# A change to a kernel

A Trainium2 kernel in Tile. Each change is traced through the code before it is run; then its result is given, and at the end why.

## The inputs

From the reference program:

~~~python
kernel_name = 'mk_gnn_resnorm_d1_gnn_r8_98109c'
_drawn_inputs = setup_inputs
def setup_inputs(seed: int=0):
    np.random.seed(seed)
    _w = jnp.asarray
    def _rec_inputs():
        import jax
        import jax.numpy as jnp
        _gk = jax.random.key(seed)
        x = -8.776e-05 + 1 * jax.random.normal(jax.random.fold_in(_gk, 1), (12500, 128), jnp.float32)
        src = jax.random.randint(jax.random.fold_in(_gk, 2), (400000,), 0, 12500, jnp.int32)
        dst = jnp.minimum((12500 * jax.random.uniform(jax.random.fold_in(_gk, 3), (400000,)) ** 2.0).astype(jnp.int32), 99999)
        _o = jnp.argsort(dst, stable=True)
        src = src[_o]
        dst = dst[_o]
        edge_weight = jax.random.uniform(jax.random.fold_in(_gk, 12), (400000,), jnp.float32, 0.0, 12)
        return (x, src, dst, edge_weight)
    x, src, dst, edge_weight = _rec_inputs()
    def _L0_gnn_setup():
        import jax, jax.numpy as jnp
        import numpy as np
        import math
        N_ATOMS = 5000
        HIDDEN = 128
        NUM_RBF = 50
        CUTOFF = 10.0
        N_EDGES = 80000
        key = jax.random.key(seed)
        ks = jax.random.split(key, 12)
        s = lambda fan_in: 1.0 / np.sqrt(fan_in)
        inp = {'h': jax.random.normal(ks[0], (N_ATOMS, HIDDEN), dtype=jnp.float32), 'edge_index': jax.random.randint(ks[1], (2, N_EDGES), 0, N_ATOMS, dtype=jnp.int64), 'distances': jax.random.uniform(ks[2], (N_EDGES,), dtype=jnp.float32) * 12.0, 'fw1': jax.random.uniform(ks[3], (NUM_RBF, HIDDEN), jnp.float32, -s(NUM_RBF), s(NUM_RBF)), 'fb1': jnp.zeros((HIDDEN,), jnp.float32), 'fw2': jax.random.uniform(ks[4], (HIDDEN, HIDDEN), jnp.float32, -s(HIDDEN), s(HIDDEN)), 'fb2': jnp.zeros((HIDDEN,), jnp.float32), 'pw': jax.random.uniform(ks[5], (HIDDEN, HIDDEN), jnp.float32, -s(HIDDEN), s(HIDDEN)), 'pb': jnp.zeros((HIDDEN,), jnp.float32), 'mw1': jax.random.uniform(ks[6], (HIDDEN, HIDDEN), jnp.float32, -s(HIDDEN), s(HIDDEN)), 'mb1': jnp.zeros((HIDDEN,), jnp.float32), 'mw2': jax.random.uniform(ks[7], (HIDDEN, HIDDEN), jnp.float32, -s(HIDDEN), s(HIDDEN)), 'mb2': jnp.zeros((HIDDEN,), jnp.float32)}
        return inp
    _L0_gnn_all = _L0_gnn_setup()
    _L0_gnn_in = {k: v for k, v in _L0_gnn_all.items() if k in ('fw1', 'fb1', 'fw2', 'fb2', 'pw', 'pb', 'mw1', 'mb1', 'mw2', 'mb2')}
    del _L0_gnn_all
    return {'x': x, 'src': src, 'dst': dst, 'edge_weight': edge_weight, 'L0_gnn_fw1': _L0_gnn_in['fw1'], 'L0_gnn_fb1': _L0_gnn_in['fb1'], 'L0_gnn_fw2': _L0_gnn_in['fw2'], 'L0_gnn_fb2': _L0_gnn_in['fb2'], 'L0_gnn_pw': _L0_gnn_in['pw'], 'L0_gnn_pb': _L0_gnn_in['pb'], 'L0_gnn_mw1': _L0_gnn_in['mw1'], 'L0_gnn_mb1': _L0_gnn_in['mb1'], 'L0_gnn_mw2': _L0_gnn_in['mw2'], 'L0_gnn_mb2': _L0_gnn_in['mb2']}
def setup_inputs(seed=0):
    import zlib
    import numpy as np
    out = dict(_drawn_inputs(seed))
    spreads = {'L0_gnn_fb1': (0.0, 0.8),
     'L0_gnn_fb2': (0.0, 0.346),
     'L0_gnn_pb': (0.0, 0.432),
     'L0_gnn_mb1': (0.0, 0.512),
     'L0_gnn_mb2': (0.0, 0.1)}
    factors = {'edge_weight': 4.688, 'L0_gnn_fw1': 8.0, 'L0_gnn_fw2': 7.36, 'L0_gnn_pw': 3.245}
    for name, (base, spread) in spreads.items():
        noise = np.random.default_rng([zlib.crc32(name.encode()), seed]).standard_normal(out[name].shape)
        drawn = base * np.exp(spread * noise) if base else spread * noise
        out[name] = jnp.asarray(drawn.astype(out[name].dtype))
    for name, factor in factors.items():
        out[name] = (out[name] * factor).astype(out[name].dtype)
    return out
~~~

## The kernel

This version passes the check below. Parts that the changes do not touch are left out, as marked.

~~~python
import math
from contextlib import ExitStack
import concourse.bass as bass
import concourse.tile as tile
from concourse import mybir
from concourse.bass import ds
from concourse.masks import make_identity
from concourse._compat import with_exitstack
F32 = mybir.dt.float32
BF16 = mybir.dt.bfloat16
I32 = mybir.dt.int32
AF = mybir.ActivationFunctionType
OP = mybir.AluOpType
AX = mybir.AxisListType
PSUM = bass.MemoryType.PSUM
DRAM = bass.MemoryType.DRAM
P = 128
CUTOFF = 10.0
NUM_RBF = 50
KR = NUM_RBF + 1
LN_EPS = 1e-5
W = 128
QT = 4
QE = QT * P
WS = 500
# ... lines 26 to 42 stand in the diff
PACK_US = 1.5
DONE = (0.162, 4.9)
TAIL = {84: 4, 88: 3, 91: 2, 93: 3, 96: 2}
NODES = 70
@with_exitstack
def kernel_body(
    ctx: ExitStack,
    tc: tile.TileContext,
    x: bass.AP,
    src: bass.AP,
    dst: bass.AP,
# ... lines 54 to 60 left out
    mw1: bass.AP,
    mb1: bass.AP,
    mw2: bass.AP,
    mb2: bass.AP,
    out: bass.AP,
):
    nc = tc.nc
    N, H = x.shape
    E = src.shape[0]
    R_MAX = max(ROWS)
    NT = -(-N // P)
# ... lines 72 to 78 stand in the diff
    width = CUTOFF / NUM_RBF * 0.5
    keep = ctx.enter_context(tc.tile_pool(name="keep", bufs=1))
    dram = ctx.enter_context(tc.tile_pool(name="dram", bufs=1, space=DRAM))
    work = ctx.enter_context(tc.tile_pool(name="work", bufs=2))
    ps = ctx.enter_context(tc.tile_pool(name="ps", bufs=2, space=PSUM))
    x_sb = {}
    def load_x(t0, n=None):
        t = work.tile([P, 4, H], F32, name="x4", bufs=8)
        node_dma(t0, t, x, False, n)
        x_sb[t0] = t
    def rows(t0, n=None):
        n = n or TAIL.get(t0, 4)
        return [min(P, N - t * P) for t in range(t0, min(t0 + n, NT))]
# ... lines 92 to 100 stand in the diff
    def load_rows(c):
        raw[c] = []
        for name, ap, dt in (("r_d", edge_weight, I32), ("r_dst", dst, I32), ("r_src", src, I32)):
            t = work.tile([P, R_MAX], dt, name=name, bufs=2)[:, :ROWS[c]]
            v = ap[P * sum(ROWS[:c]):P * sum(ROWS[:c + 1])].rearrange("(r l) -> r l", r=P)
            nc.sync.dma_start(t, v if ap is not edge_weight else v.bitcast(I32))
            raw[c].append(t)
    order = ctx.enter_context(tc.manual_schedule())
    ident = keep.tile([P, P], F32, name="ident")
    make_identity(nc, ident)
    iota_i = keep.tile([P, WS], I32, name="iota_i")
    nc.gpsimd.iota(iota_i, pattern=[[1, WS]], base=0, channel_multiplier=0)
    part_i = keep.tile([P, 1], I32, name="part_i")
# ... lines 114 to 123 stand in the diff
                eng.dma_start(v[:, w0:w0 + n], zero_i[:, :n])
    clear_packed(0, nc.gpsimd)
    aggT = keep.tile([P, N], F32, name="aggT")
    to_clear = [(n0, min(n0 + WS, N)) for n0 in range(0, N, WS)]
    def clear(pieces=1, to=N):
        while pieces and to_clear and to_clear[0][0] < to:
            a, b = to_clear.pop(0)
            nc.scalar.activation(aggT[:, a:b], iota_n[:, :b - a], AF.Copy, scale=0.0)
# ... lines 132 to 134 left out
    def load(name, shape, ap, eng=nc.sync):
        t = keep.tile(shape, F32, name=name)
        eng.dma_start(t, ap)
        return t
    def load_bias(name, ap, eng=nc.sync):
        return load(name + "_f", [96, H], row(ap).to_broadcast([96, H]), eng)
# ... lines 141 to 147 stand in the diff
    fw2_sb, mw1_sb, mw2_sb = (keep.tile([H, H], F32, name=k)
                              for k in ("fw2_sb", "mw1_sb", "mw2_sb"))
    loads = [(w1_sb[p0 + a:p0 + b], ap) for p0 in (0, 64)
             for a, b, ap in ((0, NUM_RBF, fw1), (NUM_RBF, KR, row(fb1)))]
    loads += [(fb2_f, row(fb2).to_broadcast([96, H])), (fw2_sb, fw2)]
    loads_later = [(mb1_f, row(mb1).to_broadcast([96, H])), (mb2_f, row(mb2).to_broadcast([96, H])),
                   (mw1_sb, mw1), (mw2_sb, mw2)]
    eps = keep.tile([P, 1], F32, name="eps")
    nc.vector.memset(eps, LN_EPS)
    half_pi = keep.tile([P, 1], F32, name="half_pi")
    nc.vector.memset(half_pi, math.pi / 2)
    warm = keep.tile([P, 1], F32, name="warm")
    nc.scalar.copy(warm, half_pi)
    ones = keep.tile([P, P], F32, name="ones")
    nc.vector.memset(ones, 1.0)
    ones_b = keep.tile([96, QE], BF16, name="ones_b")
    nc.vector.memset(ones_b, 1.0)
    bias_b = {}
# ... lines 166 to 174 stand in the diff
    part_f = keep.tile([P, 1], F32, name="part_f")
    nc.vector.tensor_copy(part_f, part_i)
    even = keep.tile([64, 64], F32, name="even")
    nc.vector.tensor_copy(even.rearrange("p (m t) -> p m t", t=2),
# ... lines 179 to 192 stand in the diff
        nc.vector.tensor_scalar(k_f, part_f, 64.0, -64.0, op0=OP.is_ge, op1=OP.mult)
        nc.vector.tensor_add(k_f, k_f, part_f)
        nc.vector.tensor_scalar(rbf_scale, k_f, float(NUM_RBF), None, op0=OP.is_lt)
        nc.vector.tensor_scalar(rbf_bias, k_f, -CUTOFF / (NUM_RBF - 1), rbf_scale,
                                op0=OP.mult, op1=OP.mult)
    def part_of(name, t, k, less=True):
        p = keep.tile([96, H], BF16, name=f"{name}_p{k}")
        nc.scalar.copy(p, t)
# ... lines 201 to 207 stand in the diff
            nc.tensor.matmul(to[:m, a:a + c, :], ones_b[:, :m], bias_b[:, :c, :], start=True,
                             stop=False)
            for k in range(a, a + c):
                nc.tensor.matmul(to[:m, k, :], lT[:, k * P:k * P + m], w, start=False,
                                 stop=(k == a + c - 1))
    srci = keep.tile([P, NP, 2], I32, name="srci")
    cut = keep.tile([P, NP, 2], F32, name="cut")
    dl = keep.tile([P, NP, 2], F32, name="dl")
    base_i = keep.tile([1, NP], I32, name="base_i")
    cnt = keep.tile([P, NC_], F32, name="cnt")
    span = keep.tile([P, NC_], F32, name="span")
    run = keep.tile([P, 1], F32, name="run")
    bad_i = keep.tile([1, 3], I32, name="bad_i")
    late_f = keep.tile([P, NC_], F32, name="late_f")
    nc.vector.memset(late_f, 0.0)
    lim = keep.tile([64, NC_], F32, name="lim")
    def limits():
        for c in range(NC_):
            nc.vector.tensor_scalar(lim[:, c:c + 1], part_f[:64], float(2 * QB[c] - DONE[1]), 0.0,
                                    op0=OP.add, op1=OP.max)
        nc.vector.scalar_tensor_tensor(lim, lim, DONE[0], lim, op0=OP.mult, op1=OP.mult)
# ... lines 229 to 231 left out
    near_d = dram.tile([NP, 2 * P], F32, name="near_d")
    free = [ps.tile([P, 512], F32, name=f"bank{k}", bufs=1) for k in range(4)]
    held = []
    def bank():
        while not free:
            go_on(held[0])
        return free.pop(0)
    def twice_silu(ph, s, t):
        nc.scalar.activation(t, ph, AF.Tanh, scale=0.5)
# ... lines 241 to 248 left out
        nc.scalar.activation(to, to, AF.Sin, bias=half_pi[:to.shape[0]], scale=-math.pi / CUTOFF)
    LB = RB + SB
    def one(n):
        return 0.14 + 0.00112 * n
    def two_a_cycle(n):
        return 0.13 + 0.0006 * n
    clock = [4.2]
    pool = [0.0]
    there_at = {}
    summed = {}
    awake = [0.0] * NC_
    known = [0]
# ... lines 261 to 273 stand in the diff
        R, CAP = ROWS[c], CAPS[c]
        bits = (R - 1).bit_length()
        def rowed(dt, name, n=R, bufs=1):
# ... lines 277 to 283 stand in the diff
        nc.vector.tensor_scalar(drop, r_d.bitcast(F32), CUTOFF, None, op0=OP.is_gt)
        yield two_a_cycle(R) + 0.1
        gone = rowed(F32, "gone")
        nc.vector.tensor_tensor_scan(gone, drop, drop, 0.0, op0=OP.add, op1=OP.max)
        yield one(2 * R)
        nc.vector.tensor_scalar(cnt[:, c:c + 1], gone[:, R - 1:R], -1.0, float(R),
                                op0=OP.mult, op1=OP.add)
        step = rowed(I32, "step")
        nc.vector.scalar_tensor_tensor(step, drop, 0.0, gone, op0=OP.is_equal, op1=OP.mult)
# ... lines 293 to 304 stand in the diff
        relc = rowed(F32, "drop")
        nc.vector.tensor_scalar(relc, rel, -127.5, None, op0=OP.add)
        yield two_a_cycle(R)
        nc.vector.tensor_reduce(span[:, c:c + 1], relc, AX.X, OP.max, apply_absolute_value=True)
        yield one(R)
        nodes = rowed(I32, "nodes", bufs=2)
        nc.vector.scalar_tensor_tensor(nodes, rel, SB, r_src, op0=OP.logical_shift_left,
                                       op1=OP.bitwise_or)
        yield one(R)
        nc.vector.scalar_tensor_tensor(nodes, step, LB, nodes, op0=OP.logical_shift_left,
                                       op1=OP.bitwise_or)
# ... lines 316 to 394 stand in the diff
        part = paired(I32, "part")
        nc.vector.tensor_scalar(part, two, SB, (1 << SB) - 1, op0=OP.logical_shift_right,
                                op1=OP.bitwise_and)
        f_src = paired(F32, "f_src")
        if c == NC_ - 1:
            spread = paired(F32, "f_cut")
            nc.vector.scalar_tensor_tensor(spread, two, float(1 << 2 * SB), iota_n[:np_, :256],
                                           op0=OP.is_lt, op1=OP.mult)
            nc.vector.tensor_add(f_src, part, spread)
            nc.vector.tensor_scalar(f_src, f_src, float(N - 1), None, op0=OP.min)
# ... lines 405 to 414 left out
        def later():
            if c > 1:
                awake[c] = clock[0] + 5.0
            return 0.0 if c > 1 else 0.5
        def to_places(f, to):
            t, tp = turned()
            for j in range(2):
                nc.tensor.transpose(tp[:, j, :np_], f[:, j * P:(j + 1) * P], ident[:np_, :np_])
            yield later()
            nc.vector.tensor_copy(to[:, p0:p0 + np_, :].rearrange("p r j -> p j r"),
                                  tp[:, :, :np_])
# ... lines 426 to 433 stand in the diff
        part = paired(I32, "part")
        nc.vector.tensor_scalar(part, two, (1 << SB) - 1, None, op0=OP.bitwise_and)
        base = work.tile([64, 1], F32, name="base")[:np_]
        nc.vector.tensor_scalar(base, part[:, 0:1], float((CLEARED if c <= CLEAR_C else N) - W),
                                None, op0=OP.min)
        yield 0.6
        if c < WIDE_C:
            t, tp = turned()
            nc.tensor.matmul(tp[:np_, 0, 0:1], even[:np_, :np_], base, start=True, stop=True)
            yield later()
            base = work.tile([64, 1], F32, name="base")[:np_]
            nc.vector.tensor_copy(base, tp[:np_, 0, 0:1])
            back(t)
            yield 0.7
        f_dl = paired(F32, "f_dl")
        nc.vector.tensor_scalar(f_dl, part, base, None, op0=OP.subtract)
        yield from to_places(f_dl, dl)
        t, tp = turned()
        nc.tensor.matmul(tp[0:1, 0, :np_], base, ident[:np_, :np_], start=True, stop=True)
        yield later()
        nc.vector.tensor_copy(base_i[:, p0:p0 + np_], tp[0:1, 0, :np_])
        back(t)
# ... lines 456 to 463 stand in the diff
        nc.scalar.activation(f_cut, f_cut, AF.Sin, scale=math.pi / (2 * CUTOFF))
        nc.scalar.activation(f_cut, f_cut, AF.Square)
        nc.vector.tensor_reduce(low[:np_, c:c + 1], length.bitcast(F32), AX.X, OP.min)
        yield 1.0
        inside = paired(F32, "inside")
        nc.vector.scalar_tensor_tensor(inside, f_dl, 0.0, mark, op0=OP.is_ge, op1=OP.mult)
        yield 0.42
        nc.vector.scalar_tensor_tensor(inside, f_dl, float(W), inside, op0=OP.is_lt, op1=OP.mult,
                                       accum_out=took[:np_, c:c + 1])
        yield 0.42
# ... lines 474 to 477 left out
    def turn(t0, x4=None):
# ... lines 479 to 489 left out
    def project(t0):
# ... lines 491 to 497 left out
        free.append(b)
        node_dma(t0, hp, proj, True, 4)
    def multiply(q):
        turn("got", got_of[q])
        b = bank()
        h = b.rearrange("p (k f) -> p k f", k=4)
        rows_times(h, xT_of.pop("got"), pw_sb, bias_b["pb"], [P] * 4)
        nc.scalar.copy(got_of[q], h)
        free.append(b)
# ... lines 507 to 523 stand in the diff
                in_offset=bass.IndirectOffsetOnAxis(ap=i, axis=0))
        got_of[q] = got
    def quads(o):
        return [q for q in (2 * o, 2 * o + 1) if q < NL]
    def radial(o, lengths, eng=None):
        d = work.tile([P, QE], F32, name="d", bufs=3)
        for h, ap in enumerate(lengths):
            (eng or nc.sync).dma_start(d[h * 64:h * 64 + 64], ap.to_broadcast([64, QE]))
# ... lines 532 to 555 left out
    def first(o):
        rbf, n = rbf_of.pop(o)
        ph = ps.tile([P, 2, QE], F32, name="ph", bufs=1)
        for h in range(n):
            p0 = h * 64
# ... lines 561 to 577 left out
    def message(q, js=(0, QT)):
# ... lines 579 to 586 left out
    def place(q):
        hot = own(q, "hot", 1)
        for j in range(QT):
            at = 2 * q + j // 2, slice(j % 2, j % 2 + 1)
# ... lines 591 to 595 left out
    def sum_up(q, msg, js=range(QT)):
# ... lines 597 to 617 left out
    def add(q, ks=(0, 1)):
        pa = pa_of[q]
        for k in ks[:windows(q)]:
            to = aggT[:, ds(bases.pop((q, k)), W)]
            nc.vector.tensor_add(to, to, pa[:, k * W:(k + 1) * W])
    late = {}
    z_of, zs_of, py_of, st_of = {}, {}, {}, {}
    straight = set()
    def node_first(t0):
        n = sum(rows(t0))
        pz = bank()
        nc.tensor.matmul(pz[:, :n], bias_b["mb1"][:, 0, :], ones_b[:, :n], start=True, stop=False)
# ... lines 630 to 636 stand in the diff
        t = work.tile([P, QE], F32, name="zt", tag="xT", bufs=3)
        nc.scalar.activation(t[:, :n], pz[:, :n], AF.Tanh, scale=0.5)
        z_of[t0] = pz, t
    def node_silu(t0):
        if t0 in straight:
            return
# ... lines 643 to 649 stand in the diff
        py_of[t0] = bank()
        rows_times(py_of[t0].rearrange("p (k f) -> p k f", k=4), zs_of.pop(t0),
                   mw2_sb if t0 in straight else late["mw2"], bias_b["mb2"], rows(t0))
    def node_stats(t0, st):
        r = rows(t0)
        y, b = x_sb[t0], py_of.pop(t0)
        py = b.rearrange("p (k f) -> p k f", k=4)
        for a, c, m in alike(r):
            nc.vector.scalar_tensor_tensor(y[:m, a:a + c], y[:m, a:a + c], 2.0, py[:m, a:a + c],
                                           op0=OP.mult, op1=OP.add)
# ... lines 660 to 662 left out
    def deviations(group, st):
        n = sum(len(rows(t)) for t in group)
        both = work.tile([P, 16, 2], F32, name="both_m", bufs=2)[:, :n]
# ... lines 666 to 672 left out
    def scales(group, both, s):
        n = s.shape[1]
        r, by = (work.tile([P, 16], F32, name=k, bufs=2)[:, :n] for k in ("rs", "by"))
        nc.vector.reciprocal(r, s)
        nc.vector.scalar_tensor_tensor(by, both[:, :, 0], -0.5, r, op0=OP.mult, op1=OP.mult)
        at = 0
# ... lines 679 to 681 left out
    def normalize(t0, rs, by, on=()):
        y = x_sb.pop(t0)
        for k, m in enumerate(rows(t0)):
# ... lines 685 to 687 left out
            else:
                nc.scalar.activation(y[:m, k, :], y[:m, k, :], AF.Identity, bias=by[:m, k:k + 1],
                                     scale=rs[:m, k:k + 1])
# ... lines 691 to 698 left out
        for t0 in every:
# ... lines 700 to 708 left out
    for t0 in range(0, min(TAIL), 4):
# ... lines 710 to 716 left out
    def nodes(q):
# ... lines 718 to 721 left out
        for k, t0 in enumerate(early):
# ... lines 723 to 736 left out
        for k, t0 in enumerate(TAIL):
# ... lines 738 to 754 left out
    def count():
# ... lines 756 to 762 left out
        nc.vector.tensor_reduce(miss[:, 2:3], late_f, AX.X, OP.min)
        nc.vector.tensor_scalar(miss[:, 2:3], miss[:, 2:3], 0.0, None, op0=OP.is_lt)
        nc.vector.tensor_reduce(miss[:, 3:4], low, AX.X, OP.min)
        nc.vector.tensor_scalar(miss[:, 3:4], miss[:, 3:4], -2 * CUTOFF, None, op0=OP.is_lt)
        cp = bank()
        nc.tensor.matmul(cp[:1, :5], ones[:, 0:1], miss[:, :5], start=True, stop=True)
        nc.vector.tensor_reduce(miss[0:1, 0:1], cp[:1, :4], AX.X, OP.add)
        nc.vector.tensor_scalar(miss[0:1, 1:2], cp[:1, 4:5], float(-NL * QE), 0.0,
                                op0=OP.add, op1=OP.max)
        nc.vector.tensor_add(miss[0:1, 2:3], miss[0:1, 0:1], miss[0:1, 1:2])
# ... lines 773 to 779 stand in the diff
        v = next(chunks[c], None)
        if v is None:
            todo.remove(c)
        else:
            clock[0] += v
    def pack_until(us, among=2):
        while clock[0] < us and todo and todo[0] < among:
            have = [c for c in todo[:2] if c < among]
            c = next((c for c in have if awake[c] <= clock[0]), None)
            if c is None:
                clock[0] = min([us] + [awake[c] for c in have])
            else:
                go_on(c)
    def multiplies(to):
# ... lines 794 to 812 stand in the diff
        if k > 1:
            first(k - 2)
            silu(k - 2)
    for k, t0 in enumerate(tiles):
        if k + AHEAD_X < len(tiles):
            load_x(tiles[k + AHEAD_X], 4)
        if loads and k >= 4 and k % 2 == 0:
            nc.sync.dma_start(*loads.pop(0))
        if k == 12:
            clear_packed(1, nc.sync)
        if k in (16, 19, 22):
            if k > 16:
# ... lines 825 to 847 stand in the diff
            ahead(k - len(tiles) + 4)
    while known[0] < QB[2]:
# ... lines 850 to 855 stand in the diff
    basis(3)
    place(0)
    def octs(q):
        return q // 4 * 2 + 2 + q % 4
    some, counted = None, []
    for q in range(NL - 1):
# ... lines 862 to 871 stand in the diff
        if loads_later and q >= 8:
            nc.sync.dma_start(*loads_later.pop(0))
        radials(q // 2 + 5)
        msg = message(q)
        if q + 2 < NL:
            second(q + 2)
        if q % 4 < 2 and 2 * octs(q) < NL:
            first(octs(q))
# ... lines 880 to 893 left out
        clock[0] = max(clock[0], there_at[q])
        summed[q] = clock[0] + 0.7
# ... lines 896 to 919 left out
    for t0 in (93, 96):
# ... lines 921 to 923 left out
    for t0 in (93, 96):
# ... lines 925 to 950 left out
    def everything():
        nc.vector.memset(aggT, 0.0)
        def again(e0, seen):
# ... lines 954 to 957 left out
            idx = column(src, I32, "idx")
# ... lines 959 to 967 left out
            fold(wgt, lengths, work.tile([P, QT], F32, name="fold_f", bufs=1),
                 work.tile([P, QT], I32, name="fold_i", bufs=1))
# ... lines 970 to 984 left out
            for n0 in range(0, N, WS):
                n = min(WS, N - n0)
                at = work.tile([P, QT], F32, name="at")
# ... lines 988 to 1013 left out
def kernel(**inputs):
# ... lines 1015 to 1021 left out
    for name in _INS:
        a = _np.ascontiguousarray(inputs[name])
        arrays[f"in_{name}_dram"] = a
        args.append(nc.dram_tensor(f"in_{name}_dram", a.shape, _mybir.dt.from_np(a.dtype), kind="ExternalInput").ap())
    shape = tuple(_np.shape(inputs["x"]))
    args.append(nc.dram_tensor("out_0_dram", shape, _mybir.dt.float32, kind="ExternalOutput").ap())
# ... lines 1028 to 1031 left out
~~~

## The check

Each version is built for the chip and then run in the instruction-level simulator with its race detector on. The run must end, and the outputs must be finite and agree with the reference within bounds. A version can fail by a data race, a semaphore race, a deadlock, NaN or inf, wrong values, a read of memory that it has not written, or a refusal by the build. The simulator fills memory that was never written with NaN and refuses most reads of bytes that still belong to an earlier tile. Tile gives a tile its slot at its first write; tiles of one tag take their slots in the order in which the code first writes them, while other ready work may be reordered; a deadlock over slots is found when the kernel is built.

## Change 1, to the kernel above

~~~diff
--- before.py
+++ after.py
@@ -26,17 +26,22 @@
 SB = 14
 RB = 8
 ROWS = (180, 435, 500, 512, 512, 512, 474)
-CAPS = (58, 124, 136, 136, 136, 136, 132)
+CAPS = (54, 124, 136, 136, 136, 136, 132)
 QB = (0, 7, 26, 48, 70, 93, 115, 141)
 NC_ = len(QB) - 1
 WIDE_C = 4
 NQ = QB[-1]
 NL = 139
 AHEAD = 3
-AHEAD_X = 4
-FROM_X = 8
-GOT = 8
-LATER = 24, 4
+AHEAD_X = 7
+FROM_X = 9
+GOT = 13
+LATER = 39, (0, 1, 2, 3, 8, 9, 10, 11, 12)
+OTHERS = 4, 5, 6, 7
+OWN_4 = 40
+DIRECT = 12
+LISTS = 5
+SPILL = 4
 CLEARED = 3000
 CLEAR_Q = 28
 CLEAR_C = 2
@@ -72,7 +77,7 @@
     NP = 2 * NQ
     MW = 2 * (NQ * QE + QE)
     CLEAR = (0, 128 * P, 384 * P, MW)
-    assert H == P == W and GOT == LATER[1] + 4 and LATER[0] % GOT == 0
+    assert H == P == W and DIRECT % QT == 0 and LISTS <= 5
     assert E == P * sum(ROWS) and E % P == 0 and W <= N <= 1 << SB
     assert R_MAX < 1 << (32 - RB - SB) and MW % P == 0 and len(CAPS) == len(ROWS) == NC_
     assert all(cap <= r for cap, r in zip(CAPS, ROWS))
@@ -92,9 +97,13 @@
     def alike(r):
         full = sum(1 for m in r if m == P)
         return [v for v in ((0, full, P), (full, len(r) - full, r[-1])) if v[1]]
+    def by_tile(v, n):
+        return v.rearrange("f (p t) -> f t p", p=P) if n % P == 0 else v
+    def in_turn(v, n):
+        return v.rearrange("f (t p) -> f t p", p=P) if n % P == 0 else v
     def node_dma(t0, sb, dr, store, n=None):
         for a, m, k in alike(rows(t0, n)):
-            d = dr[(t0 + a) * P:(t0 + a) * P + m * k].rearrange("(t p) f -> p t f", p=k)
+            d = dr[(t0 + a) * P:(t0 + a) * P + m * k].rearrange("(p t) f -> p t f", p=k)
             s = sb[:k, a:a + m]
             nc.sync.dma_start(d, s) if store else nc.sync.dma_start(s, d)
     raw = {}
@@ -114,10 +123,10 @@
     nc.gpsimd.iota(part_i, pattern=[[0, 1]], base=0, channel_multiplier=1)
     zero_i = keep.tile([P, 376], I32, name="zero_i")
     nc.gpsimd.memset(zero_i, 0)
-    packed = dram.tile([3, MW], I32, name="packed")
+    packed = dram.tile([LISTS, MW], I32, name="packed")
     def clear_packed(k, eng):
         a, b = CLEAR[k:k + 2]
-        for i in range(3):
+        for i in range(LISTS if k == 0 else 3):
             v = packed[i, a:b].rearrange("(p w) -> p w", p=P)
             for w0 in range(0, (b - a) // P, 376):
                 n = min(376, (b - a) // P - w0)
@@ -141,7 +150,7 @@
     load_rows(0)
     pb_f = load_bias("pb", pb, nc.scalar)
     pw_sb = load("pw_sb", [H, H], pw, nc.scalar)
-    for t0 in range(0, 4 * AHEAD_X, 4):
+    for t0 in range(0, 16, 4):
         load_x(t0, 4)
     w1_sb = keep.tile([P, H], F32, name="w1_sb")
     fb2_f, mb1_f, mb2_f = (keep.tile([96, H], F32, name=k) for k in ("fb2_f", "mb1_f", "mb2_f"))
@@ -166,9 +175,9 @@
     for name in ("pb", "fb2", "mb1", "mb2"):
         bias_b[name] = keep.tile([96, 4, H], BF16, name=name + "_b")
         nc.vector.memset(bias_b[name], 0.0)
-    took = keep.tile([P, NC_], F32, name="took")
+    took = keep.tile([P, NC_ + 1], F32, name="took")
     nc.vector.memset(took, 0.0)
-    low = keep.tile([P, NC_], F32, name="low")
+    low = keep.tile([P, NC_ + 1], F32, name="low")
     nc.vector.memset(low, 0.0)
     iota_n = keep.tile([P, WS], F32, name="iota_n")
     nc.vector.tensor_copy(iota_n, iota_i)
@@ -179,14 +188,20 @@
                           ident[:64, 0:64:2][:, :, None].to_broadcast([64, 32, 2]))
     before = keep.tile([P, P], F32, name="before")
     nc.vector.tensor_scalar(before, iota_n[:, :P], part_f, None, op0=OP.is_gt)
-    third, side, end = (keep.tile([P, 1], F32, name=k) for k in ("third", "side", "end"))
-    def sides():
-        nc.vector.tensor_scalar(third, part_f, -1.0, 1.0 / 3, op0=OP.add, op1=OP.mult)
+    FIRST_W = 2 * DIRECT * P
+    turns, end = (keep.tile([P, 1], F32, name=k) for k in ("turns", "end"))
+    side_of = {}
+    def sides(n):
+        side = side_of[n] = keep.tile([P, 1], F32, name=f"side{n}")
+        nc.vector.tensor_scalar(turns, part_f, -(n // 2), 1.0 / n, op0=OP.add, op1=OP.mult)
         for v in (1.5, -1.5):
-            nc.vector.tensor_scalar(third, third, v * (1 << 23), None, op0=OP.add)
-        nc.vector.scalar_tensor_tensor(side, third, -3.0, part_f, op0=OP.mult, op1=OP.add)
-        nc.vector.tensor_scalar(side, side, float(MW), None, op0=OP.mult)
-        nc.vector.tensor_scalar(end, part_f, 2.0, float(2 * NQ * QE), op0=OP.mult, op1=OP.add)
+            nc.vector.tensor_scalar(turns, turns, v * (1 << 23), None, op0=OP.add)
+        nc.vector.scalar_tensor_tensor(side, turns, -float(n), part_f, op0=OP.mult, op1=OP.add)
+        nc.vector.tensor_scalar(side, side, float(MW), float(FIRST_W), op0=OP.mult, op1=OP.add)
+    def ends():
+        nc.vector.tensor_scalar(end, part_f, 2.0, float(2 * NQ * QE - FIRST_W),
+                                op0=OP.mult, op1=OP.add)
+    sides(LISTS)
     k_f, rbf_scale, rbf_bias = (keep.tile([P, 1], F32, name=k)
                                 for k in ("k_f", "rbf_scale", "rbf_bias"))
     def centers():
@@ -201,7 +216,7 @@
         nc.scalar.copy(bias_b[name][32 * k:32 * k + 1],
                        p[32 * k:32 * k + 1, None, :].to_broadcast([1, 4, H]))
         if k < 2 and less:
-            nc.vector.tensor_sub(t, t, p)
+            (nc.gpsimd if name == "pb" else nc.vector).tensor_sub(t, t, p)
         return lambda: nc.vector.tensor_sub(t, t, p)
     def rows_times(to, lT, w, bias_b, r):
         for a, c, m in alike(r):
@@ -261,13 +276,189 @@
     fetched = [0]
     most = [FROM_X]
     times = [0]
+    def place_of(q):
+        n, later = LATER
+        return q % GOT if q < n else later[(q - n) % len(later)]
+    def before_it(q):
+        return max((m for m in range(q) if place_of(m) == place_of(q)), default=-1)
+    def room(q):
+        n = q
+        while n < NL and before_it(n) < q:
+            n += 1
+        return n
     def fetches(until, most):
-        while fetched[0] < min(most, known[0]) and pool[0] <= until:
-            q = fetched[0]
-            fetch(q, table=x if q < FROM_X else None)
-            pool[0] = max(pool[0], summed.get(q - (GOT if q < sum(LATER) else LATER[1]), 0.0)) + 5.15
+        while fetched[0] < QT * min(most, known[0]) and pool[0] <= until:
+            q, j = divmod(fetched[0], QT)
+            fetch(q, table=x if q < FROM_X else None, js=(j,))
+            if j == 0:
+                pool[0] = max(pool[0], summed.get(before_it(q), 0.0))
+            pool[0] += 1.29
             there_at[q] = pool[0] + 2.2
             fetched[0] += 1
+    def parts(n):
+        return [(a, b) for a, b in ((0, n // 16 * 16), (n // 16 * 16, n)) if b > a]
+    def columns(c, nodes, r_d, first, D, CAP, at_i):
+        n = CAP - D
+        front = nodes[:, D:CAP]
+        def rowed(dt, name):
+            return work.tile([P, max(CAPS)], dt, name=name, bufs=1)[:, :CAP]
+        to = rowed(I32, "to")[:, D:]
+        nc.vector.tensor_scalar(to, front, SB, (1 << RB) - 1, op0=OP.logical_shift_right,
+                                op1=OP.bitwise_and)
+        nc.vector.tensor_scalar(to, to, first, None, op0=OP.add)
+        yield 0.4
+        both = rowed(I32, "both")[:, D:]
+        nc.vector.tensor_scalar(both, front, (1 << SB) - 1, SB, op0=OP.bitwise_and,
+                                op1=OP.logical_shift_left)
+        nc.vector.tensor_tensor(both, both, to, OP.bitwise_or)
+        yield 0.4
+        there = rowed(I32, "there")
+        nc.vector.tensor_scalar(there, iota_n[:, :CAP], cnt[:, c:c + 1], -1.0,
+                                op0=OP.is_lt, op1=OP.mult)
+        line = work.tile([P, max(CAPS), 2], I32, name="line", bufs=2)[:, :n]
+        nc.vector.scalar_tensor_tensor(line[:, :, 0], both, 1 << 2 * SB, there[:, D:],
+                                       op0=OP.bitwise_or, op1=OP.bitwise_and)
+        nc.vector.tensor_tensor(line[:, :, 1], r_d[:, D:CAP], there[:, D:], OP.bitwise_and)
+        yield 0.6
+        fetches(clock[0], most[0])
+        pool[0] = max(pool[0], clock[0]) + 1.35
+        nc.gpsimd.indirect_dma_start(
+            out=packed.rearrange("s (w o) -> (s w) o", o=1),
+            out_offset=bass.IndirectOffsetOnAxis(ap=at_i[:, 0:1], axis=0),
+            in_=line.rearrange("p e w -> p (e w)"), in_offset=None)
+        return there
+    def place_at(at, side):
+        at_f = work.tile([P, 1], F32, name="at_f")
+        nc.vector.tensor_scalar(at_f, at[:, 0:1], 2.0, end, op0=OP.mult, op1=OP.min)
+        at_i = work.tile([P, 1], I32, name="at_i")
+        nc.vector.tensor_add(at_i, at_f, side)
+        return at_i
+    def shift(to, go, frm, k, n):
+        nc.vector.copy_predicated(to[:, :n], go[:, k:n + k], frm[:, k:n + k])
+    def reach(c, b, bits):
+        return min(ROWS[c] - (1 << b), CAPS[c] + sum(1 << j for j in range(b + 1, bits)))
+    def moving(go, nodes, b, m):
+        nc.vector.tensor_scalar(go[:, :m], nodes[:, :m], 31 - LB - b, 31,
+                                op0=OP.logical_shift_left, op1=OP.arith_shift_right)
+    def resting(after, go, nodes, m):
+        nc.vector.scalar_tensor_tensor(after[:, :m], go[:, :m], -1, nodes[:, :m],
+                                       op0=OP.bitwise_xor, op1=OP.bitwise_and)
+    direct = {}
+    def pack_first():
+        c, R, CAP, D = 0, ROWS[0], CAPS[0], DIRECT
+        bits = (R - 1).bit_length()
+        def rowed(dt, name, bufs=1):
+            return work.tile([P, R_MAX], dt, name=name, bufs=bufs)[:, :R]
+        def few(dt, name):
+            return work.tile([P, D], dt, name=name, bufs=1)
+        r_d, r_dst, r_src = raw[c]
+        first = work.tile([P, 1], F32, name="first")
+        nc.vector.tensor_copy(first, r_dst[:, 0:1])
+        drop = rowed(F32, "drop")
+        nc.vector.tensor_scalar(drop, r_d.bitcast(F32), CUTOFF, None, op0=OP.is_gt)
+        yield two_a_cycle(R) + 0.1
+        gone = rowed(F32, "gone")
+        nc.vector.tensor_tensor_scan(gone, drop, drop, 0.0, op0=OP.add, op1=OP.max)
+        yield one(2 * R)
+        step = rowed(I32, "step")
+        nc.vector.scalar_tensor_tensor(step, drop, 0.0, gone, op0=OP.is_equal, op1=OP.mult)
+        yield one(R) + 0.1
+        rel = rowed(I32, "rel")
+        nc.vector.tensor_scalar(rel, r_dst, first, None, op0=OP.subtract)
+        yield two_a_cycle(R)
+        nodes = rowed(I32, "nodes", 2)
+        nc.vector.scalar_tensor_tensor(nodes, rel, SB, r_src, op0=OP.logical_shift_left,
+                                       op1=OP.bitwise_or)
+        yield one(R)
+        nc.vector.scalar_tensor_tensor(nodes, step, LB, nodes, op0=OP.logical_shift_left,
+                                       op1=OP.bitwise_or)
+        yield one(R)
+        masks = []
+        for b in range(bits):
+            n, k = reach(c, b, bits), 1 << b
+            go = quad_sb[GOT - 1 - b // 2].rearrange("p j f -> p (j f)").bitcast(I32)
+            go = go[:, b % 2 * 256:b % 2 * 256 + R]
+            masks.append(go)
+            moving(go, nodes, b, n + k)
+            yield two_a_cycle(n + k)
+            if b < bits - 1:
+                after = rowed(I32, "nodes", 2)
+                resting(after, go, nodes, n + k)
+                yield one(n + k)
+                shift(after, go, nodes, k, n)
+                nodes = after
+            else:
+                shift(nodes, go, nodes, k, n)
+            yield one(n)
+        p_d = DIRECT // 2
+        nc.vector.tensor_scalar(srci[:, :p_d, :].rearrange("p r j -> p (r j)"), nodes[:, :D],
+                                (1 << SB) - 1, None, op0=OP.bitwise_and)
+        clock[0] += 0.2
+        pool[0] = clock[0] + 0.4
+        known[0] = D // QT
+        fetches(clock[0] + 0.1, FROM_X)
+        nc.vector.tensor_scalar(cnt[:, c:c + 1], gone[:, R - 1:R], -1.0, float(R),
+                                op0=OP.mult, op1=OP.add)
+        rest = work.tile([P, 1], F32, name="rest", bufs=1)
+        nc.vector.tensor_scalar(rest, cnt[:, c:c + 1], float(-D), 0.0, op0=OP.add, op1=OP.max)
+        nc.vector.tensor_copy(run, rest)
+        at = bank()
+        held.append(c)
+        nc.tensor.matmul(at[:, 0:1], before, rest, start=True, stop=True)
+        nc.tensor.matmul(at[:, 1:2], ones[0:1, :], first[0:1, :], start=True, stop=True)
+        yield 0.4
+        for b in range(bits):
+            shift(r_d, masks[b], r_d, 1 << b, reach(c, b, bits))
+            if b % 2:
+                yield 2 * one(reach(c, b, bits))
+        ends()
+        at_i = place_at(at, side_of[LISTS])
+        yield 0.6
+        there = yield from columns(c, nodes, r_d, first, D, CAP, at_i)
+        awake[c] = pool[0] + 3.5
+        low_f = few(F32, "low_f")
+        nc.vector.tensor_scalar(low_f[:, 0:1], at[:, 1:2], float(CLEARED - W), None, op0=OP.min)
+        nc.vector.tensor_copy(base_i[:, :p_d], low_f[0:1, 0:1].to_broadcast([1, p_d]))
+        nc.vector.tensor_sub(low_f[:, 1:2], first, low_f[:, 0:1])
+        held.remove(c)
+        free.append(at)
+        part = few(I32, "part_d")
+        nc.vector.tensor_scalar(part, nodes[:, :D], SB, (1 << RB) - 1, op0=OP.logical_shift_right,
+                                op1=OP.bitwise_and)
+        dl_d = dl[:, :p_d, :].rearrange("p r j -> p (r j)")
+        nc.vector.tensor_scalar(dl_d, part, low_f[:, 1:2], None, op0=OP.add)
+        length = few(I32, "length_d")
+        nc.vector.tensor_tensor(length, r_d[:, :D], there[:, :D], OP.bitwise_and)
+        nc.sync.dma_start(near_d[:p_d].rearrange("r (j p) -> p r j", j=2),
+                          length.bitcast(F32).rearrange("p (r j) -> p r j", j=2))
+        yield 1.2
+        direct["rest"] = lambda: direct_rest(length, dl_d, few, p_d)
+        relc = rowed(F32, "drop")
+        nc.vector.tensor_scalar(relc, rel, -127.5, None, op0=OP.add)
+        yield two_a_cycle(R)
+        nc.vector.tensor_reduce(span[:, c:c + 1], relc, AX.X, OP.max, apply_absolute_value=True)
+        yield one(R)
+        centers()
+        limits()
+        sides(3)
+        clock[0] += 2.2
+        yield from unpack(c)
+    def direct_rest(length, dl_d, few, p_d):
+        D = DIRECT
+        mark = few(F32, "mark_d")
+        nc.vector.tensor_scalar(mark, iota_n[:, :D], cnt[:, 0:1], -1.0, op0=OP.is_lt, op1=OP.mult)
+        f_cut = few(F32, "cut_d")
+        nc.vector.tensor_scalar(f_cut, length.bitcast(F32), -2 * CUTOFF, 2 * CUTOFF,
+                                op0=OP.max, op1=OP.min)
+        nc.scalar.activation(f_cut, f_cut, AF.Sin, scale=math.pi / (2 * CUTOFF))
+        nc.scalar.activation(f_cut, f_cut, AF.Square)
+        nc.vector.tensor_reduce(low[:, NC_:], length.bitcast(F32), AX.X, OP.min)
+        inside = few(F32, "inside_d")
+        nc.vector.scalar_tensor_tensor(inside, dl_d, 0.0, mark, op0=OP.is_ge, op1=OP.mult)
+        nc.vector.scalar_tensor_tensor(inside, dl_d, float(W), inside, op0=OP.is_lt, op1=OP.mult,
+                                       accum_out=took[:, NC_:])
+        nc.vector.scalar_tensor_tensor(cut[:, :p_d, :].rearrange("p r j -> p (r j)"), f_cut, -1.0,
+                                       mark, op0=OP.add, op1=OP.mult)
     def pack(c):
         if 1 < c < NC_ - 1:
             load_rows(c + 1)
@@ -277,7 +468,6 @@
             return work.tile([P, max(n, R_MAX) if n == R else max(CAPS)], dt, name=name,
                              bufs=bufs)[:, :n]
         r_d, r_dst, r_src = raw[c]
-        dma = nc.gpsimd if c == 0 else nc.sync
         first = work.tile([P, 1], F32, name="first")
         nc.vector.tensor_copy(first, r_dst[:, 0:1])
         drop = rowed(F32, "drop")
@@ -293,12 +483,9 @@
         yield one(R) + 0.1
         at = bank()
         held.append(c)
-        nc.tensor.matmul(at[:, 0:1], before, cnt[:, c:c + 1], start=True, stop=(c == 0))
-        if c:
-            nc.tensor.matmul(at[:, 0:1], ones, run, start=False, stop=True)
-            nc.vector.tensor_add(run, run, cnt[:, c:c + 1])
-        else:
-            nc.vector.tensor_copy(run, cnt[:, 0:1])
+        nc.tensor.matmul(at[:, 0:1], before, cnt[:, c:c + 1], start=True, stop=False)
+        nc.tensor.matmul(at[:, 0:1], ones, run, start=False, stop=True)
+        nc.vector.tensor_add(run, run, cnt[:, c:c + 1])
         rel = rowed(I32, "rel")
         nc.vector.tensor_scalar(rel, r_dst, first, None, op0=OP.subtract)
         yield two_a_cycle(R)
@@ -316,79 +503,57 @@
         yield one(R)
         for b in range(bits):
             if b == 2:
-                at_f = work.tile([P, 1], F32, name="at_f")
-                nc.vector.tensor_scalar(at_f, at[:, 0:1], 2.0, end, op0=OP.mult, op1=OP.min)
+                at_i = place_at(at, side_of[3])
                 held.remove(c)
                 free.append(at)
-                at_i = work.tile([P, 1], I32, name="at_i")
-                nc.vector.tensor_add(at_i, at_f, side)
                 yield 0.4
-            k = 1 << b
-            n = min(R - k, CAP + sum(1 << j for j in range(b + 1, bits)))
+            n, k = reach(c, b, bits), 1 << b
             go = rowed(I32, "go")
-            nc.vector.tensor_scalar(go[:, :n + k], nodes[:, :n + k], 31 - LB - b, 31,
-                                    op0=OP.logical_shift_left, op1=OP.arith_shift_right)
+            moving(go, nodes, b, n + k)
             yield two_a_cycle(n + k)
-            m = go[:, k:n + k]
             if b < bits - 1:
                 after = rowed(I32, "nodes", bufs=2)
-                nc.vector.scalar_tensor_tensor(after[:, :n + k], go[:, :n + k], -1,
-                                               nodes[:, :n + k], op0=OP.bitwise_xor,
-                                               op1=OP.bitwise_and)
+                resting(after, go, nodes, n + k)
                 yield one(n + k)
-                nc.vector.copy_predicated(after[:, :n], m, nodes[:, k:n + k])
+                shift(after, go, nodes, k, n)
                 nodes = after
             else:
-                nc.vector.copy_predicated(nodes[:, :n], m, nodes[:, k:n + k])
+                shift(nodes, go, nodes, k, n)
             yield one(n)
-            nc.vector.copy_predicated(r_d[:, :n], m, r_d[:, k:n + k])
+            shift(r_d, go, r_d, k, n)
             yield one(n)
-        front = nodes[:, :CAP]
-        to = rowed(I32, "to", CAP)
-        nc.vector.tensor_scalar(to, front, SB, (1 << RB) - 1, op0=OP.logical_shift_right,
-                                op1=OP.bitwise_and)
-        nc.vector.tensor_scalar(to, to, first, None, op0=OP.add)
-        yield 0.4
-        both = rowed(I32, "both", CAP)
-        nc.vector.tensor_scalar(both, front, (1 << SB) - 1, SB, op0=OP.bitwise_and,
-                                op1=OP.logical_shift_left)
-        nc.vector.tensor_tensor(both, both, to, OP.bitwise_or)
-        yield 0.4
-        there = rowed(I32, "there", CAP)
-        nc.vector.tensor_scalar(there, iota_n[:, :CAP], cnt[:, c:c + 1], -1.0,
-                                op0=OP.is_lt, op1=OP.mult)
-        line = work.tile([P, max(CAPS), 2], I32, name="line", bufs=2)[:, :CAP]
-        nc.vector.scalar_tensor_tensor(line[:, :, 0], both, 1 << 2 * SB, there,
-                                       op0=OP.bitwise_or, op1=OP.bitwise_and)
-        nc.vector.tensor_tensor(line[:, :, 1], r_d[:, :CAP], there, OP.bitwise_and)
-        yield 0.6
-        fetches(clock[0], most[0])
-        pool[0] = max(pool[0], clock[0]) + 1.35
-        nc.gpsimd.indirect_dma_start(
-            out=packed.rearrange("s (w o) -> (s w) o", o=1),
-            out_offset=bass.IndirectOffsetOnAxis(ap=at_i[:, 0:1], axis=0),
-            in_=line.rearrange("p e w -> p (e w)"), in_offset=None)
-        awake[c] = pool[0] + (3.5 if c == 0 else 0.0 if c == 1 else 4.0)
-        if c == 0:
-            centers()
-            limits()
-            clock[0] += 1.2
-        else:
-            awake[0] = 0.0
-            if c > 1:
-                yield 0
-        p0, np_ = 2 * QB[c], 2 * (QB[c + 1] - QB[c])
+        yield from columns(c, nodes, r_d, first, 0, CAP, at_i)
+        awake[c] = pool[0] + 3.0
+        awake[0] = 0.0
+        yield 0
+        yield from unpack(c)
+    def unpack(c):
+        p0, p1 = 2 * QB[c] + (DIRECT // 2 if c == 0 else 0), 2 * QB[c + 1]
+        np_ = p1 - p0
         pair = work.tile([64, 3, 512], I32, name="pair", bufs=1)
-        dma.dma_start(pair[:np_], packed[:, p0 * 512:(p0 + np_) * 512]
-                          .rearrange("s (p w) -> p s w", w=512))
-        awake[c] = max(awake[c], clock[0]) + (10.5 if c == 1 else 3.5)
+        def listed(t, a, b, l0, l1):
+            nc.sync.dma_start(t[a:b, :l1 - l0],
+                              packed[l0:l1, (p0 + a) * 512:(p0 + b) * 512]
+                              .rearrange("s (p w) -> p s w", w=512))
+        for a, b in parts(np_):
+            listed(pair, a, b, 0, 3)
+        if c < 2:
+            more_ = np_ if c == 0 else SPILL
+            also = work.tile([P, 2, QE], F32, name="s", bufs=3).bitcast(I32)
+            listed(also, 0, more_, 3, LISTS)
+        awake[c] = max(awake[c], clock[0]) + 3.5
         yield 0
+        if c < 2:
+            nc.vector.tensor_tensor(pair[:more_, :LISTS - 3], pair[:more_, :LISTS - 3],
+                                    also[:more_, :LISTS - 3], OP.bitwise_or)
+            yield 1.2
         def paired(dt, name):
             return work.tile([64, 256], dt, name=name, bufs=1)[:np_]
         length = paired(I32, "length")
         nc.vector.tensor_tensor(pair[:np_, 0], pair[:np_, 0], pair[:np_, 1], OP.bitwise_or)
         nc.vector.tensor_tensor(length, pair[:np_, 0, 1::2], pair[:np_, 2, 1::2], OP.bitwise_or)
-        dma.dma_start(near_d[p0:p0 + np_], length.bitcast(F32))
+        for a, b in parts(np_):
+            nc.sync.dma_start(near_d[p0 + a:p0 + b], length[a:b].bitcast(F32))
         stored.add(c)
         two = paired(I32, "two")
         nc.vector.tensor_tensor(two, pair[:np_, 0, ::2], pair[:np_, 2, ::2], OP.bitwise_or)
@@ -426,8 +591,8 @@
             back(t)
         yield from to_places(f_src, srci)
         clock[0] += 1.2
+        pool[0] = max(pool[0], clock[0] + 0.4)
         if c == 0:
-            pool[0] = clock[0] + 0.4
             awake[0] = math.inf
         known[0] = QB[c + 1]
         yield 0
@@ -456,8 +621,9 @@
         yield 2.2
         mark = paired(F32, "mark")
         nc.vector.tensor_scalar(mark, two, float(1 << 2 * SB), -1.0, op0=OP.is_ge, op1=OP.mult)
-        nc.vector.scalar_tensor_tensor(late_f[:np_, c:c + 1], base, lim[:np_, c:c + 1],
-                                       mark[:, 0:1], op0=OP.is_lt, op1=OP.mult)
+        if c:
+            nc.vector.scalar_tensor_tensor(late_f[:np_, c:c + 1], base, lim[:np_, c:c + 1],
+                                           mark[:, 0:1], op0=OP.is_lt, op1=OP.mult)
         f_cut = paired(F32, "f_cut")
         nc.vector.tensor_scalar(f_cut, length.bitcast(F32), -2 * CUTOFF, 2 * CUTOFF,
                                 op0=OP.max, op1=OP.min)
@@ -507,17 +673,16 @@
     d_of, rbf_of, ph_of, t_of, s_of, pu_of, got_of, pa_of, hot_of = ({} for _ in range(9))
     quad_sb = [keep.tile([P, QT, H], F32, name=f"quad{k}") for k in range(GOT)]
     def own(q, name, also):
-        k = q % (4 if q >= LATER[0] + GOT else 2)
+        k = q % (4 if q >= OWN_4 else 2)
         if k > 1:
-            return quad_sb[LATER[1] + 2 * also + k - 2]
+            return quad_sb[OTHERS[2 * also + k - 2]]
         if (name, k) not in own_sb:
             own_sb[name, k] = keep.tile([P, QT, H], F32, name=f"{name}{k}")
         return own_sb[name, k]
     own_sb = {}
-    def fetch(q, idx=None, table=None):
-        q_at = q if q >= 0 else NQ
-        got = quad_sb[q % (GOT if q_at < LATER[0] else LATER[1])]
-        for j in range(QT):
+    def fetch(q, idx=None, table=None, js=range(QT)):
+        got = quad_sb[place_of(q) if q >= 0 else 0]
+        for j in js:
             i = srci[:, 2 * q + j // 2, j % 2:j % 2 + 1] if idx is None else idx[:, j:j + 1]
             nc.gpsimd.indirect_dma_start(
                 out=got[:, j, :], out_offset=None, in_=proj if table is None else table,
@@ -630,7 +795,7 @@
         nc.tensor.matmul(pz[:, :n], mw1_sb, aggT[:, t0 * P:t0 * P + n], start=False, stop=True)
         if t0 in straight:
             s = work.tile([P, QE], F32, name="zs", tag="hp", bufs=3)
-            nc.scalar.activation(s[:, :n], pz[:, :n], AF.Silu)
+            nc.scalar.activation(in_turn(s[:, :n], n), by_tile(pz[:, :n], n), AF.Silu)
             free.append(pz)
             zs_of[t0] = s
             return
@@ -643,7 +808,8 @@
         n = sum(rows(t0))
         pz, t = z_of.pop(t0)
         s = work.tile([P, QE], F32, name="zs", tag="hp", bufs=3)
-        nc.vector.scalar_tensor_tensor(s[:, :n], t[:, :n], 1.0, pz[:, :n], op0=OP.add, op1=OP.mult)
+        nc.vector.scalar_tensor_tensor(in_turn(s[:, :n], n), by_tile(t[:, :n], n), 1.0,
+                                       by_tile(pz[:, :n], n), op0=OP.add, op1=OP.mult)
         free.append(pz)
         zs_of[t0] = s
     def node_second(t0):
@@ -773,7 +939,7 @@
         free.append(cp)
         nc.vector.tensor_copy(bad_i, miss[0:1, 0:3])
     stored = set()
-    chunks = [pack(c) for c in range(NC_)]
+    chunks = [pack(c) if c else pack_first() for c in range(NC_)]
     todo = list(range(NC_))
     tiles = list(range(0, NT, 4))
     def go_on(c):
@@ -794,19 +960,14 @@
         while times[0] < min(FROM_X, to):
             multiply(times[0])
             times[0] += 1
-    go_on(0)
-    part_of("pb", pb_f, 0)
-    go_on(0)
-    sides()
-    clock[0] += 1.0
-    part_of("pb", pb_f, 1)
-    clock[0] += 0.6
+    for k in range(3):
+        part_of("pb", pb_f, k)
     load_rows(1)
-    go_on(0)
+    for t0 in range(16, 4 * AHEAD_X, 4):
+        load_x(t0, 4)
     turn(tiles[0])
-    part_of("pb", pb_f, 2)
     turn(tiles[1])
-    tensor = 8.0
+    tensor = 8.7
     def ahead(k):
         if k < 2:
             basis(k)
@@ -825,23 +986,19 @@
                 take_off()
                 clock[0] += 0.3
             take_off = part_of("fb2", fb2_f, (k - 16) // 3, False)
-        if k == 17:
+        if k == 10:
             load_rows(2)
-            awake[2] = tensor + 10.0
+            awake[2] = tensor + 8.0
         project(t0)
         clear(1, CLEARED)
         if k + 2 < len(tiles):
             turn(tiles[k + 2])
-        tensor += 2.25
-        among = 2 if k < 17 else 3
-        pack_until(tensor, among)
+        tensor += 1.65
+        pack_until(tensor, 2 if k < 10 else 3)
         fetches(tensor, FROM_X)
-        while times[0] < min(fetched[0], 4) and there_at[times[0]] <= tensor:
-            multiply(times[0])
-            times[0] += 1
-            tensor += 2.1
-            pack_until(tensor, among)
-            fetches(tensor, FROM_X)
+        if k == 18:
+            direct.pop("rest")()
+            clock[0] += 1.5
         if k in (17, 20, 23):
             radials((k - 14) // 3)
         if k >= len(tiles) - 4:
@@ -850,6 +1007,7 @@
         go_on(todo[0])
     assert not loads
     fetches(clock[0], FROM_X)
+    multiplies(1)
     for q in (0, 1):
         second(q)
     basis(2)
@@ -862,10 +1020,10 @@
         while todo and todo[0] <= chunk_of(min(q + 3, NQ - 1)):
             go_on(todo[0])
         nodes(q)
-        most[0] = min(NL, max(min(q + GOT, sum(LATER)), q + LATER[1]))
+        most[0] = room(q)
         fetches(clock[0], most[0])
         fetches(math.inf, min(NL, q + AHEAD + 1))
-        assert fetched[0] > min(NL - 1, q + AHEAD)
+        assert fetched[0] > QT * min(NL - 1, q + AHEAD)
         multiplies(q + 2)
         if q >= CLEAR_Q:
             clear()
~~~

### Trace

Step 1. Inventory, in diff order.
- Constants: `CAPS[0]` 58→54, `AHEAD_X` 7, `FROM_X` 9, `GOT` 13, a tuple `LATER`, and `OTHERS`, `OWN_4`, `DIRECT=12`, `LISTS=5`, `SPILL=4`.
- Assert replaced.
- `node_dma` reads and stores rows as `(p t)`; `by_tile`/`in_turn` are new.
- `packed` gets 5 lists; the first clear covers all 5.
- `took`, `low` gain a column; `side` becomes `side_of[n]`; `end` is reduced by `FIRST_W`.
- `part_of` subtracts "pb" on gpsimd.
- Fetches go per column j; `place_of`, `before_it`, `room` are new.
- `columns`, `place_at`, `shift`, `pack_first`, `direct_rest` are new; `pack` is split and `unpack` added, with a borrowed `"s"` tile.
- `own`, `fetch`, the node SiLU layout, the projection loop's timing, `multiplies(1)` and `room(q)` change.

Step 2. Does the `(p t)` layout stay consistent? A full group of 4 puts node 4p+t at (p, t). Projection loads and stores through the same view, so `proj` is in node order. For output, `aggT` columns are in node order; `by_tile` reads column 4p+t and `in_turn` writes t*128+p, the block that `rows_times` takes for k=t. Group 96 has rows [128, 84], n=212, 212 % 128 ≠ 0: both helpers are identities, and its DMAs have t=1. For 88, n=384 works with t=3. Consistent.

Step 3. List placement. `turns` rounds (p-2)/5, so side = p mod 5 times MW plus 3072. The kept fraction is 10/56.256=0.178, so a row of 180 keeps about 32, and about 20 remain after 12. A row writes 42 entries; the next row of its list starts about 100 later. Chunk 1 uses 3 lists and is a later DMA to the same DRAM tile; Tile orders the write after write. The largest offset is `end` plus `side`: 2*127+2*NQ*QE plus 272 words, below MW. This holds.

Step 4. Reads of lists 3 and 4. `unpack(0)`: p0=6, p1=14, np_=8, `parts(8)` gives only (0, 8). Those 2048 edges lie under about 2560 remaining. `unpack(1)`: pairs 14..17, words 7168..9216, inside the cleared 16384. Chunk 0's data ends near edge 4096, below 18*256=4608. Nothing unwritten is read.

Step 5. Direct columns. `srci[:, :6, :]` gets 12 columns, quads 0..2. `at[:, 1:2]` has its own start=True in a bank whose first group is finished. The Trainium skill, "PSUM — Partial Sum Buffer", says such a start clears bits and leaves data, so `at[:, 0:1]` survives. Operands are [1,128] and [1,1] in F32: legal. Chunk 0 reaches dst about 41, so one window of 128 covers it.

Step 6. Masks in quads 12..9: b=0..7 gives `GOT - 1 - b // 2` = 12,12,11,11,10,10,9,9 and columns 0..179 or 256..435 of 512. Fetches before the main loop are capped at `FROM_X`, quads 0..8. No clash.

Step 7. Quad places. q=38 uses 12; q=39 uses 0 (before it 26); q=43 uses 8 (34); q=47 uses 12 (38); q=48 uses 0 (39). `room(38)` stops at 47. At the end the cycle is 9, more than `AHEAD`+1. `OTHERS` 4..7 last hold quads 30..33, and `own` borrows them first at q=42. The assert: 4*(q+4) > 4*(q+3). Fine.

Step 8. The `"s"` tile, bufs=3: `silu(0)` and `silu(1)` can hold two, `also` a third. `also` is last read at the OR. No stall from that.

Step 9. Single-buffer tags across the interleaving of chunks 0 and 1. Before the change, chunk 0 computed `relc` from `rel` ahead of its scatter and sleep; afterwards it read only paired tiles. Now `pack_first` writes `rel = rowed(I32, "rel")`, bufs=1, early, and reads it again in `nc.vector.tensor_scalar(relc, rel, -127.5, ...)` after `yield from columns`, after `awake[c] = pool[0] + 3.5`, and after `yield 1.2`. Can chunk 1 write its own `"rel"` in between?

Step 10. Running it. Call T the clock as `columns` issues the scatter. `pool[0] = max(pool[0], clock[0]) + 1.35`, so awake[0] ≥ T+4.85. After `yield 1.2` the clock is T+1.2. `pack_until` looks at `todo[:2]` = [0, 1]; chunk 0 sleeps, `awake[1]` is 0.0, so `go_on(1)` runs.
- Trip 1: `drop`, 0.49, T+1.69. Chunk 0's `drop` was last read by `step`, so the slot is free.
- Trip 2: `gone`, one(870)=1.11, T+2.80. Chunk 0's `gone` was last read for `cnt`.
- Trip 3: `step`, 0.73, T+3.53.
- Trip 4: `at = bank()`, then chunk 1's `rel` is written at T+3.53, before T+4.85.

Could something force chunk 0 on earlier? `bank()` calls `go_on(held[0])`, but 0 was removed from `held`. The added `clock[0]` bumps stand at k≥16, while T lies near 20 with `tensor = 8.7 + 1.65` per tile, so k is about 7. Nothing shown does.

Step 11. Consequence. Chunk 1's `rel` has the same pool and name, with one slot. Its first write needs chunk 0's `rel` released, which depends on all its readers, `relc` included. `relc` stands later in the code on the same engine, Vector, under `tc.manual_schedule()`. The write waits for the release; the release waits for an instruction queued behind the write. A manual schedule suggests the written order is kept, and `relc` not brought forward, though its implementation is not printed.

Step 12. Remaining places. `direct.pop("rest")` at k=18: chunk 0 wakes long before tensor is about 40, so the key exists. `length_d` and its mates are single-use names. `tensor_sub` on gpsimd takes SBUF operands only, legal. `multiplies(1)` needs quad 0 fetched; `columns` and every tile call `fetches` well before. `unpack(0)` skips `late_f` column 0, which was memset. The five extra quad tiles add 10 KiB per partition; the total cannot be formed.

Step 13. Weighing. Data layout, list separation and quad reuse all hold on the printed lines. The one failure is the `"rel"` tag: a bufs=1 tile held over chunk 0's sleep while chunk 1 claims it. It would be met when the kernel is built, before any value is computed. The expected result is a slot deadlock; the doubt left is whether the scheduler may still move `relc` forward.

Verdict before the run: it deadlocks (chance of passing: 27 in 100).

### Result

The version deadlocked.

~~~text
DeadlockException: Deadlock detected!
Tile rel_464 (needed by I-465, InstTensorScalarPtr from kernel.py::490) is waiting for a slot of tag 'rel' (without tag= or offset=, a tile's tag is its name) of pool 'work' (bufs=1); all of that tag's slots are held by rel_242.
If the tiles on a line above must be live at the same time, raise bufs= for their tag or give some of them another tag.
  line 1186, in kernel: with _tile.TileContext(nc) as tc:
~~~

## Trying a fix

Steps 9 to 11 found this fault. The slot of `rel` (bufs=1) is held by rel_242, chunk 0's tile, and rel_464, chunk 1's, waits for it. A repair has to issue `relc`, the last reader, before `yield 1.2` lets chunk 1 in; this costs no new slot.

~~~diff
--- before.py
+++ after.py
@@ -432,11 +432,9 @@
         nc.sync.dma_start(near_d[:p_d].rearrange("r (j p) -> p r j", j=2),
                           length.bitcast(F32).rearrange("p (r j) -> p r j", j=2))
-        yield 1.2
         direct["rest"] = lambda: direct_rest(length, dl_d, few, p_d)
         relc = rowed(F32, "drop")
         nc.vector.tensor_scalar(relc, rel, -127.5, None, op0=OP.add)
-        yield two_a_cycle(R)
         nc.vector.tensor_reduce(span[:, c:c + 1], relc, AX.X, OP.max, apply_absolute_value=True)
-        yield one(R)
+        yield 1.2 + two_a_cycle(R) + one(R)
         centers()
         limits()
~~~

Chunk 0 now reads `rel` and its second `drop` tile for the last time before the sleep, so chunk 1 finds both slots free on the in-order Vector queue. No tile is added. Chunk 1 starts 0.58 later on the model clock, still reaches `b == 2` well after chunk 0 has called `sides(3)`. The risk left is a second fault that the build error hid, such as a tile in left-out lines of the main loop. Chance of passing: 77 in 100.

The patched version passed the check.

The run confirms that with `relc` and its reduce placed before the yield, the build finds no slot deadlock and no second fault shows; the patched version was not run on a chip. The patch cures the fault for the check and keeps the direct columns and the separate lists. It gives up only the later place of those two instructions: on the model clock chunk 1 starts 0.58 later. The sentence before the run that a repair "has to issue `relc`" before the yield is too strict: the message also names raising `bufs=` for the tag or giving one tile another tag, which would keep the order at the price of a second slot; neither was tried.

## Why change 1 failed

The rule that decides the case is the stated slot rule, which the message bears out: a tile of a tag with one slot cannot be first written until the earlier holder's last reader is done, and here that reader was written later for the same engine. The starting kernel had the same names and single slot, but chunk 0 read `rel` for `relc` before it set `awake[c]`, so chunk 1 was not run in between.

On a chip. The build stops while the instructions are being ordered, so no program exists and nothing reaches a chip.

The trace in hindsight. Steps 9 to 11 decided it. Step 10's sums recount correctly, but its "T lies near 20" and "k is about 7" are false: the yields and `clock[0]` bumps from 4.2 add up to about 18.1, which the call with tensor 18.6 reaches, at k=5. Its sentence that the added `clock[0]` bumps stand at k≥16 is false too: `pack_first` itself adds 0.2, before T, and 2.2, after chunk 0 has woken. The conclusion stands, because neither of these wakes chunk 0 in the gap and the bumps at k≥16 are still later.

The doubt in step 11, whether the scheduler would move `relc` forward, is settled: it did not. Step 8 rested on left-out lines for the other users of `"s"`; the patched version keeps that tile unchanged and passes.

To carry over. When a change moves a generator's sleep or yield relative to its last read of a tile, check whether other code that runs in the gap first writes enough tiles of the same tag to need the held slot (with `bufs=1`, one is enough), and whether the read that frees the slot then stands behind that write. Where a modelled clock picks the generator, add it up until that write.
